# A change to a kernel

A Trainium2 kernel in raw Bass. Each change is traced through the code before it is run; then its result is given, and at the end why.

## The inputs

From the reference program:

~~~python
kernel_name = 'mk_lm_tower_d1_tok_ids2048_r4_fed445'
~~~

The reference program's inputs, by name, type and shape:

~~~text
x: int32 [16, 512]
L0_tok_weight: float32 [8000, 64]
L0_attn_Wq: float32 [512, 512]
L0_attn_bq: float32 [512]
L0_attn_Wk: float32 [512, 512]
L0_attn_bk: float32 [512]
L0_attn_Wv: float32 [512, 512]
L0_attn_bv: float32 [512]
L0_attn_Wo: float32 [512, 512]
L0_attn_bo: float32 [512]
L0_attn_spiral_weight: float32 [16]
L0_attn_helix_rotation: float32 [512]
L0_ffn_weight: float32 [512, 512]
L0_ffn_bias: float32 [512]
~~~

## The kernel

This version passes the check below. Parts that the changes do not touch are left out, as marked.

~~~python
from contextlib import ExitStack
import concourse.bass as bass
from concourse import mybir
ALU = mybir.AluOpType
ACT = mybir.ActivationFunctionType
AX_X = mybir.AxisListType.X
F32 = mybir.dt.float32
F32R = mybir.dt.float32r
BF16 = mybir.dt.bfloat16
I32 = mybir.dt.int32
U32 = mybir.dt.uint32
P = 128
B = 16
S = 512
E_DIM = 64
HEADS = 16
DH = S // HEADS
GH = 4
GROUPS = HEADS // GH
NT = S // P
STEPS = B * GROUPS
UNITS = GH * NT
DENSE_BANKS = 3
S2_BANKS = 2
AHEAD = 5
QK_ROWS = 3 * DH
QKM_ROWS = QK_ROWS + 2
EPS = 1e-5
FP8_RANGE = 448.0 * 0.8
MAGIC = 1.5 * 2.0 ** 23
DEN = 8
MID = [(0, 0, "v0"), (0, 1, "pq"), (0, 3, "pk"), (0, 4, "v1"), (0, 6, "v2"), (0, DEN, "den"), (0, 10, "v3"),
       (0, 12, "wo0"), (0, 13, "mt"), (0, 15, "wo1"),
       (1, 1, "pq"), (1, 2, "wo2"), (1, 4, "pk"), (1, 5, "wo3"), (1, 6, "mean"), (1, 7, "tu"), (1, DEN, "den"),
       (1, 9, "h0_0"), (1, 10, "h0_1"), (1, 11, "h0_2"), (1, 12, "mt"), (1, 13, "h0_3"), (1, 14, "aq"),
       (2, 0, "tr"), (2, 1, "ak"), (2, 3, "pq"), (2, 5, "pk"), (2, DEN, "den"), (2, 12, "mt"),
       (3, 1, "pq"), (3, 3, "pk"), (3, DEN, "den"), (3, 10, "av"), (3, 12, "mt")]
CENTER_AT = ((0, 14), (1, 1), (1, 4), (1, 7))
PREPARE = ("mean", "tu", "h0_0", "h0_1", "h0_2", "h0_3", "aq", "tr", "ak", "av")
WO = ("wo0", "wo1", "wo2", "wo3")
FIRST = [x for x in MID if x[2] not in WO and x[::2] != (0, "den")]
LAST = [x for x in MID if x[2] not in PREPARE and not (x[0] >= 2 and x[2] in ("pq", "pk")) and x[::2] != (3, "mt")]
PROLOGUE = [(0, 0, n) for n in ("mean", "tu", "h0_0", "h0_1", "h0_2", "h0_3", "aq", "tr", "ak")] + [
    (0, 0, "pq"), (0, 0, "pk"), (1, 0, "pq"), (1, 0, "pk"), (0, 0, "av"), (0, 0, "mt")]
EPILOGUE = [(0, 0, "den")] + [(0, 0, n) for n in WO]
ITEMS = {"prologue": PROLOGUE, "first": FIRST, "mid": MID, "last": LAST, "epilogue": EPILOGUE}
HI = ("pq", "pk", "mt", "tu", "tr", "aq", "ak", "av")
def bank_of(part, g, name):
    return [x[::2] for x in ITEMS[part]].index((g, name)) % DENSE_BANKS
def count(part, b, g, name, counts):
    def size(p, upto=None):
        return sum(1 for gg, _, n in ITEMS[p][:upto] if counts(p, gg, n))
    here = size(part, [x[::2] for x in ITEMS[part]].index((g, name)) + 1)
    if part == "prologue":
        return here
    if part == "first":
        return size("prologue") + here
    base = size("prologue") + size("first")
    if part == "mid":
        return base + (b - 1) * size("mid") + here
    base += (B - 2) * size("mid")
    return base + here if part == "last" else base + size("last") + here
def number(part, b, g, name):
    return count(part, b, g, name, lambda *x: True)
def hi_number(part, b, g, name):
    return count(part, b, g, name, lambda p, gg, n: n in HI)
def bank_number(part, b, g, name):
    bank = bank_of(part, g, name)
    return count(part, b, g, name, lambda p, gg, n: bank_of(p, gg, n) == bank)
def s2_bank(i):
    return 1 if i == UNITS - 1 and UNITS % S2_BANKS == 1 else i % S2_BANKS
def s2_back(i):
    return next(n for n in range(1, UNITS + 1) if s2_bank((i - n) % UNITS) == s2_bank(i))
def items_at(part, g, slot):
    return [n for gg, ss, n in ITEMS[part] if gg == g and ss == slot]
def for_batches(eng, body):
    body("first", 0, 0)
    with eng.Fori(0, (B - 2) // 2) as pair:
        b = eng.snap(pair * 2 + 1)
        body("mid", b, 1)
        body("mid", b + 1, 0)
    body("last", B - 1, 1)
def stand_alone(eng, sem):
    eng.sem_inc(sem, 1)
def attention_block(nc, d, xc_dram, stats):
    with ExitStack() as ctx:
        def sb(name, shape, dt=F32):
            return ctx.enter_context(nc.sbuf_tensor(name, shape, dt))
        def pb(name, shape):
            return ctx.enter_context(nc.psum_tensor(name, shape, F32))
        def sem(name):
            return ctx.enter_context(nc.semaphore(name))
        w_in = {n: sb(f"w_{n}", [P, NT, S]) for n in "qkv"}
        wo_hi, wo_lo = sb("wo_hi", [P, NT, S], F32R), sb("wo_lo", [P, NT, S], F32R)
        bq, bk, bv = sb("bq", [P, GROUPS]), sb("bk", [P, GROUPS]), sb("bv", [P, GROUPS])
        bo = sb("bo", [P, S])
        ones_mean = sb("ones_mean", [P, P])
        ones_den = sb("ones_den", [P, DH])
        ident = sb("ident", [P, P])
        q_stack = [sb(f"q_stack{g}", [P, GH, S], F32R) for g in range(GROUPS)]
        k_stack = [sb(f"k_stack{g}", [P, GH, S], F32R) for g in range(GROUPS)]
        q_hi, q_lo = sb("q_hi", [P, S], F32R), sb("q_lo", [P, S], F32R)
        k_hi, k_lo = sb("k_hi", [P, S], F32R), sb("k_lo", [P, S], F32R)
        v_sb = sb("v_sb", [P, NT, S])
        probs = sb("probs", [P, NT, GH, S])
        o_raw, o_sb = sb("o_raw", [P, S]), sb("o_sb", [P, S])
        o_hi, o_lo = sb("o_hi", [P, GROUPS, S], F32R), sb("o_lo", [P, GROUPS, S], F32R)
        h1 = sb("h1", [P, 2, S])
        xc = sb("xc", [P, 2, S])
        negmax = sb("negmax", [P, 2, NT, GH])
        m_parts = sb("m_parts", [DH + GH, S], F32R)
        ids = sb("ids", [P, NT], I32)
        emb = sb("emb", [P, NT, E_DIM])
        emb2 = sb("emb2", [P, NT, 2, E_DIM])
        cent2 = sb("cent2", [P, NT, 2, E_DIM])
        e_hi = [sb(f"e_hi{i}", [P, S], F32R) for i in range(2)]
        e_lo = [sb(f"e_lo{i}", [P, S], F32R) for i in range(2)]
        e_stk8 = [sb(f"e_stk8_{i}", [P, S], F32R) for i in range(2)]
        x_hi = sb("x_hi", [P, S], F32R)
        x_stk = sb("x_stk", [P, S], F32R)
        a_hi = {n: sb(f"a_hi_{n}", [P, S], F32R) for n in "qkv"}
        a_lo = {n: sb(f"a_lo_{n}", [P, S], F32R) for n in "qkv"}
        bn1, mv1 = sb("bn1", [P, NT, 6]), sb("mv1", [P, NT, 2])
# ... lines 124 to 131 left out
        wo_loaded = sem("wo_loaded")
        consts = sem("consts")
        pool_const = sem("pool_const")
        trig = sem("trig")
        trig_act = sem("trig_act")
# ... lines 137 to 167 left out
        def wait_done(eng, part, b, g, name):
            eng.wait_ge(dense_done[bank_of(part, g, name)], bank_number(part, b, g, name))
        wo_stage = probs[:, 0, :, :]
        L = S + GROUPS
        flat = probs[:, 1:4, :, :].rearrange("p a h n -> p (a h n)")
        def region(i):
            return flat[:, i * L:(i + 1) * L]
        rot, spiral, cosr, sinr, turn, red = (region(i) for i in range(6))
        bias_in = region(6)
        ROT_LOADS = 4
        LOADS = 7
        @block.sync
        def _(sp):
# ... lines 181 to 195 left out
            def load_ids(nb):
                sp.wait_ge(gathered, 16 * NT * nb)
                sp.dma_start(ids[:, :], d["ids"][nb]).then_inc(ids_loaded, 16)
            def stack_q(part, b, g, k, slot):
                sp.wait_ge(hi_ready, hi_number(part, b, g, "pq"))
                sp.dma_start(q_stack[slot][0:DH, :, :].bitcast(F32), q_hi[:, :].bitcast(F32)).then_inc(stack_loaded, 16)
                sp.dma_start(q_stack[slot][2 * DH:3 * DH, :, :].bitcast(F32), q_hi[:, :].bitcast(F32)).then_inc(stack_loaded, 16)
                wait_done(sp, part, b, g, "pq")
                sp.dma_start(q_stack[slot][DH:2 * DH, :, :].bitcast(F32), q_lo[:, :].bitcast(F32)).then_inc(stack_loaded, 16)
            def stack_k(part, b, g, k, slot):
                sp.wait_ge(hi_ready, hi_number(part, b, g, "pk"))
                sp.dma_start(k_stack[slot][0:DH, :, :].bitcast(F32), k_hi[:, :].bitcast(F32)).then_inc(stack_loaded, 16)
                sp.dma_start(k_stack[slot][DH:2 * DH, :, :].bitcast(F32), k_hi[:, :].bitcast(F32)).then_inc(stack_loaded, 16)
                wait_done(sp, part, b, g, "pk")
                sp.dma_start(k_stack[slot][2 * DH:3 * DH, :, :].bitcast(F32), k_lo[:, :].bitcast(F32)).then_inc(stack_loaded, 16)
            def max_rows(part, b, g, slot):
                sp.wait_ge(hi_ready, hi_number(part, b, g, "mt"))
                sp.dma_start(q_stack[slot][QK_ROWS:QK_ROWS + 1, :, :].bitcast(F32), m_parts[0:GH, :].bitcast(F32)).then_inc(m_loaded, 16)
                wait_done(sp, part, b, g, "mt")
                sp.dma_start(q_stack[slot][QK_ROWS + 1:QKM_ROWS, :, :].bitcast(F32), m_parts[DH:DH + GH, :].bitcast(F32)).then_inc(m_loaded, 16)
            def store_xc(pb_, st):
                sp.wait_ge(xc_ready, NT * pb_ + st + 1)
                sp.dma_start(xc_dram[pb_, st], xc[:, st % 2, :]).then_inc(xc_stored[st % 2], 16)
# ... lines 219 to 223 left out
            def batch(part, b, parity):
                for g in range(GROUPS):
                    has = [n for gg, _, n in ITEMS[part] if gg == g]
                    if g == 0 and part != "last":
                        load_ids(b + 1)
                    if g == 1 and part != "first":
                        store_xc(b - 1, 1)
                    if "pq" in has:
                        stack_q(part, b, g, 4 * b + g + 2, (g + 2) % GROUPS)
                    if "pk" in has:
                        stack_k(part, b, g, 4 * b + g + 2, (g + 2) % GROUPS)
                    if g == 1 and part != "first":
                        for st in range(2, NT):
                            store_xc(b - 1, st)
                    if "mt" in has:
                        max_rows(part, b, g, (g + 1) % GROUPS)
                    if g == 0 and part != "first":
                        store_xc(b - 1, 0)
# ... lines 242 to 247 left out
        def _(pe):
            def open_dense(part, b, g, name):
                n = bank_number(part, b, g, name)
                if not (isinstance(n, int) and n == 1):
                    pe.wait_ge(dense_done[bank_of(part, g, name)], n - 1)
                return ps_dense[bank_of(part, g, name)]
            def mean(ps_d, nb):
                pe.wait_ge(gathered, 16 * NT * (nb + 1))
                for tt in range(NT):
                    last = pe.matmul(ps_d[:, 0:E_DIM], ones_mean[:, :], emb[:, tt, :], start=(tt == 0), stop=(tt == NT - 1))
                last.then_inc(dense_full, 1)
            def turn_e(ps_d, nb, scaled):
                if not scaled:
                    pe.wait_ge(emb2_ready, nb + 1)
                else:
                    pe.wait_ge(ln1, 10 * (nb + 1))
                for tt in range(NT):
                    last = pe.transpose(ps_d[:, tt * P:(tt + 1) * P], emb2[:, tt, :, :].rearrange("p c e -> p (c e)"), ident[:, :])
                last.then_inc(dense_full, 1)
            def h0_rows(ps_d, nb, par, st):
                if st == 0:
                    pe.wait_ge(stk8_ready, 2 * (nb + 1))
                w = e_stk8[par][:, st * P:(st + 1) * P]
                pe.matmul(ps_d[:, :], w, e_hi[par][:, :], start=True, stop=False)
                pe.matmul(ps_d[:, :], w, e_lo[par][:, :], start=False, stop=True).then_inc(dense_full, 1)
            def make_a(ps_d, n):
                for jt in range(NT):
                    last = pe.matmul(ps_d[:, :], cent2[:, jt, :, :].rearrange("p c e -> p (c e)"), w_in[n][:, jt, :],
                                     start=(jt == 0), stop=(jt == NT - 1))
                last.then_inc(dense_full, 1)
            def project(ps_d, n, nb, g):
                pe.wait_ge(xtop_ready, nb + 1)
                pe.matmul(ps_d[:, :], a_hi[n][:, g * P:(g + 1) * P], x_stk[:, :], start=True, stop=False)
                pe.matmul(ps_d[:, :], a_lo[n][:, g * P:(g + 1) * P], x_stk[:, :], start=False, stop=True).then_inc(dense_full, 1)
            def project_v(ps_d, tt):
                w = x_stk[:, tt * P:(tt + 1) * P]
                pe.matmul(ps_d[:, :], w, a_hi["v"][:, :], start=True, stop=False)
                pe.matmul(ps_d[:, :], w, a_lo["v"][:, :], start=False, stop=True).then_inc(dense_full, 1)
            def turn_max(ps_d, k, g):
                pe.wait_ge(max_done, UNITS * (k + 1))
                for st in range(NT):
                    last = pe.transpose(ps_d[0:GH, st * P:(st + 1) * P], negmax[:, g % 2, st, :], ident[:, :])
                last.then_inc(dense_full, 1)
            def denominators(ps_d, k):
                pe.wait_ge(added, 3 * (k + 1))
                for j in range(GH):
                    last = pe.matmul(ps_d[j * DH:(j + 1) * DH, :], ones_den[:, :], probs[:, NT - 1, j, :], start=True, stop=True)
                last.then_inc(dense_full, 1)
            def out_proj(ps_d, pb_, par, st):
                if st == 0:
                    pe.wait_ge(olo_done, GROUPS * (pb_ + 1))
                w = e_stk8[par][:, st * P:(st + 1) * P]
                pe.matmul(ps_d[:, :], w, e_hi[par][:, :], start=True, stop=False)
                pe.matmul(ps_d[:, :], w, e_lo[par][:, :], start=False, stop=False)
                for c in range(NT):
                    pe.matmul(ps_d[:, :], o_hi[:, c, st * P:(st + 1) * P], wo_hi[:, c, :], start=False, stop=False)
                    pe.matmul(ps_d[:, :], o_hi[:, c, st * P:(st + 1) * P], wo_lo[:, c, :], start=False, stop=False)
                    last = pe.matmul(ps_d[:, :], o_lo[:, c, st * P:(st + 1) * P], wo_hi[:, c, :], start=False, stop=(c == NT - 1))
                last.then_inc(dense_full, 1)
            def scores_st(k, g, u, first):
                if u == 0:
                    pe.wait_ge(stack_loaded, 96 * (k + 1))
                if not (first and u < 2):
                    pe.wait_ge(max_done, UNITS * k + u - 1)
                j, st = u // NT, u % NT
                pe.matmul(ps_s1[:, u % 2, :], q_stack[g][0:QK_ROWS, j, st * P:(st + 1) * P], k_stack[g][0:QK_ROWS, j, :],
                          start=True, stop=True).then_inc(s1_full, 1)
            def scores_ts(k, g, i, first):
                if i == 0:
                    pe.wait_ge(m_loaded, 32 * (k + 1))
                back = s2_back(i)
                if not (first and i < back):
                    pe.wait_ge(exp_done, UNITS * k + i - back + 1)
                tt, j = i // GH, i % GH
                pe.matmul(ps_s2[:, s2_bank(i), :], k_stack[g][0:QKM_ROWS, j, tt * P:(tt + 1) * P], q_stack[g][0:QKM_ROWS, j, :],
                          start=True, stop=True).then_inc(s2_full, 1)
            def times_v(k, g, tt, first, part=None, b=None):
                pe.wait_ge(exp_done, UNITS * k + GH * (tt + 1))
                if g == 0:
                    wait_done(pe, part, b, 0, f"v{tt}")
                if tt == 0 and not first:
                    pe.wait_ge(raw_copied, k)
                for j in range(GH):
                    h = g * GH + j
                    last = pe.matmul(ps_o[j * DH:(j + 1) * DH, :], v_sb[:, tt, h * DH:(h + 1) * DH], probs[:, tt, j, :],
                                     start=(tt == 0), stop=(tt == NT - 1), skip_group_check=True)
                last.then_inc(pv_done, 1)
            def dense(part, b, parity, g, name):
                ps_d = open_dense(part, b, g, name)
                nb, npar = (0, 0) if part == "prologue" else (b + 1, 1 - parity)
                if name == "mean":
                    mean(ps_d, nb)
                elif name == "tu":
                    turn_e(ps_d, nb, False)
                elif name == "tr":
                    turn_e(ps_d, nb, True)
                elif name.startswith("h0_"):
                    h0_rows(ps_d, nb, npar, int(name[3]))
                elif name in ("aq", "ak", "av"):
                    if name == "aq":
                        wait_done(pe, part, b, 0 if part == "prologue" else 1, "mean")
                    make_a(ps_d, name[1])
                elif name in ("pq", "pk"):
                    if (part, g) == ("prologue", 0) or (part != "prologue" and g == 2):
                        wait_done(pe, part, b, 0 if part == "prologue" else {"pq": 1, "pk": 2}[name], "a" + name[1])
                        wait_done(pe, part, b, 0 if part == "prologue" else 2, "tr")
                    if part == "prologue":
                        project(ps_d, name[1], 0, g)
                    else:
                        project(ps_d, name[1], b + (g + 2) // GROUPS, (g + 2) % GROUPS)
                elif name[0] == "v":
                    project_v(ps_d, int(name[1]))
                elif name == "mt":
                    if part == "prologue" or (part != "last" and g == GROUPS - 1):
                        wait_done(pe, part, b, 0 if part == "prologue" else 3, "av")
                    turn_max(ps_d, 0 if part == "prologue" else GROUPS * b + g + 1, 0 if part == "prologue" else (g + 1) % GROUPS)
                elif name == "den":
                    denominators(ps_d, STEPS - 1 if part == "epilogue" else GROUPS * b + g - 1)
                else:
                    out_proj(ps_d, B - 1 if part == "epilogue" else b - 1, 1 if part == "epilogue" else 1 - parity, int(name[2]))
            pe.wait_ge(consts, 2)
            pe.wait_ge(pool_const, 2)
            for g, _, name in PROLOGUE:
                if name == "aq":
                    pe.wait_ge(w_ready, 2)
                if name == "mt":
                    for u in range(UNITS):
                        scores_st(0, 0, u, True)
                dense("prologue", 0, 0, g, name)
            pe.wait_ge(wo_ready, 2)
            pe.wait_ge(consts, 3)
            for u in range(AHEAD):
                scores_st(1, 1, u, False)
            def batch(part, b, parity):
                for g in range(GROUPS):
                    k = GROUPS * b + g
                    for i in range(UNITS):
                        for name in items_at(part, g, i):
                            dense(part, b, parity, g, name)
                        u = i + AHEAD
                        if u < UNITS and not (part == "last" and g + 1 >= GROUPS):
                            scores_st(k + 1, (g + 1) % GROUPS, u, False)
                        if u >= UNITS and not (part == "last" and g + 2 >= GROUPS):
                            scores_st(k + 2, (g + 2) % GROUPS, u - UNITS, False)
                        scores_ts(k, g, i, part == "first" and g == 0)
                        if i == 1 and not (part == "first" and g == 0):
                            times_v(k - 1, g - 1 if g else GROUPS - 1, NT - 1, False, part, b)
                        if i in (5, 9, 13):
                            times_v(k, g, (i - 5) // 4, part == "first" and g == 0, part, b)
            for_batches(pe, batch)
            times_v(STEPS - 1, GROUPS - 1, NT - 1, False)
            for g, _, name in EPILOGUE:
                dense("epilogue", B - 1, 1, g, name)
        @block.scalar
        def _(act):
            act.wait_ge(trig, 1)
            act.activation(cosr, cosr, ACT.Sin).then_inc(trig_act, 1)
            act.wait_ge(trig, 2)
            act.activation(sinr, sinr, ACT.Sin).then_inc(trig_act, 1)
            act.preload_act_table_set("natural_log_exp_and_others")
            def hi(part, b, g, name, out, bias=None):
                act.wait_ge(dense_full, number(part, b, g, name))
                src = ps_dense[bank_of(part, g, name)][0:out.shape[0], :]
                if bias is None:
                    act.copy(out, src).then_inc(hi_ready, 1)
                else:
                    act.activation(out, src, ACT.Identity, bias=bias).then_inc(hi_ready, 1)
            def dense(part, b, parity, g, name):
                nb, npar = (0, 0) if part == "prologue" else (b + 1, 1 - parity)
                if name in ("pq", "pk"):
                    gg = g if part == "prologue" else (g + 2) % GROUPS
                    kk = g if part == "prologue" else GROUPS * b + g + 2
                    if not (part == "prologue" and g == 0):
                        act.wait_ge(stack_loaded, 96 * kk)
                    out, bias = (q_hi, bq) if name == "pq" else (k_hi, bk)
                    hi(part, b, g, name, out[:, :], bias[:, gg:gg + 1])
                elif name == "tu":
                    hi(part, b, g, name, e_hi[npar][:, :])
                elif name == "tr":
                    if part != "prologue":
                        act.wait_ge(xtop_ready, nb)
                    hi(part, b, g, name, x_hi[:, :])
                elif name in ("aq", "ak", "av"):
                    hi(part, b, g, name, a_hi[name[1]][:, :])
                elif name == "mt":
                    if part != "prologue":
                        act.wait_ge(m_loaded, 32 * (GROUPS * b + g + 1))
                    hi(part, b, g, name, m_parts[0:GH, :])
                elif name[0] == "v":
                    tt = int(name[1])
                    if part != "first":
                        act.wait_ge(pv_done, NT * GROUPS * b - NT + tt + 1)
                    act.wait_ge(dense_full, number(part, b, g, name))
                    bank = bank_of(part, g, name)
                    act.copy(v_sb[:, tt, :], ps_dense[bank][:, :]).then_inc(dense_done[bank], 1)
                elif name == "den":
                    inverse_den(part, b, g)
            def inverse_den(part, b, g):
                k = STEPS - 1 if part == "epilogue" else GROUPS * b + g - 1
                if not (isinstance(k, int) and k == 0):
                    act.wait_ge(olo_done, k)
                act.wait_ge(dense_full, number(part, b, g, "den"))
                bank = bank_of(part, g, "den")
                act.activation(o_sb[:, :], ps_dense[bank][:, :], ACT.Ln).then_inc(dense_done[bank], 1)
                wait_done(act, part, b, g, "den")
                act.activation(o_sb[:, :], o_sb[:, :], ACT.Exp, scale=-1.0).then_inc(rden, 1)
            def rsqrt(nb):
                act.wait_ge(ln1, 10 * nb + 5)
                act.activation(ln1v[:, :], ve1[:, :], ACT.Ln).then_inc(rsq, 1)
                act.wait_ge(rsq, 2 * nb + 1)
                act.activation(y1[:, :], ln1v[:, :], ACT.Exp, scale=-0.5).then_inc(rsq, 1)
            def copy_raw(k, first):
                act.wait_ge(pv_done, NT * (k + 1))
                if not first:
                    act.wait_ge(o_scaled, k)
                act.copy(o_raw[:, :], ps_o[:, :]).then_inc(raw_copied, 1)
            def o_hi_part(part, b, g, k, gk):
                act.wait_ge(o_scaled, k + 1)
                if g == 1 and part in ("mid", "last"):
                    act.wait_ge(dense_full, number(part, b, 1, "wo3"))
                act.activation(o_hi[:, gk, :], o_sb[:, :], ACT.Identity, bias=bv[:, gk:gk + 1]).then_inc(ohi_done, 1)
            def center(pb_, st):
                act.wait_ge(ln2, 17 * pb_ + 4 * st + 3)
                act.wait_ge(xc_stored[st % 2], 16 + 16 * (NT // 2 * pb_ + st // 2))
                act.activation(xc[:, st % 2, :], h1[:, st % 2, :], ACT.Identity, bias=negm[:, st:st + 1]).then_inc(xc_ready, 1)
            def exp_unit(k, i, first):
                tt, j = i // GH, i % GH
                act.wait_ge(s2_full, UNITS * k + i + 1)
                if j == 0 and tt < NT - 1 and not first:
                    act.wait_ge(added, 3 * (k - 1) + tt + 1)
                act.activation(probs[:, tt, j, :], ps_s2[:, s2_bank(i), :], ACT.Exp).then_inc(exp_done, 1)
            for g, _, name in PROLOGUE:
                if name == "aq":
                    act.wait_ge(wo_loaded, 16)
                    act.copy(wo_hi[:, :, :], wo_stage).then_inc(wo_ready, 1)
                dense("prologue", 0, 0, g, name)
                if name == "h0_3":
                    rsqrt(0)
            def batch(part, b, parity):
                for g in range(GROUPS):
                    k = GROUPS * b + g
                    start = part == "first" and g == 0
                    for i in range(UNITS):
                        for name in items_at(part, g, i):
                            dense(part, b, parity, g, name)
                        if i == 3 and not start:
                            copy_raw(k - 1, part == "first" and g == 1)
                        if i == DEN + 2 and not start:
                            o_hi_part(part, b, g, k - 1, g - 1 if g else GROUPS - 1)
                        if g == 1 and i == 14 and part != "last":
                            rsqrt(b + 1)
                        if part != "first":
                            for st, at in enumerate(CENTER_AT):
                                if at == (g, i):
                                    center(b - 1, st)
                        exp_unit(k, i, start)
# ... lines 504 to 512 left out
        def _(dve):
            dve.memset(ones_mean[:, :], 1.0 / S).then_inc(consts, 1)
            dve.memset(ones_den[:, :], 1.0).then_inc(consts, 1)
            dve.wait_ge(rot_loaded, 16 * ROT_LOADS)
            two_pi = 6.283185307179586
# ... lines 518 to 521 left out
            def link(ins):
                chain[0] += 1
                ins.then_inc(trig_dve, 1)
                dve.wait_ge(trig_dve, chain[0])
# ... lines 526 to 537 left out
            def scale_weights():
                dve.wait_ge(trig_act, 2)
                dve.wait_ge(loaded, 16 * LOADS)
                for n, scale, bias, at in (("q", red, bq, 0), ("k", sinr, bk, GROUPS)):
                    dve.tensor_tensor(bias[:, :], bias_in[:, at:at + GROUPS], scale[:, S:L], ALU.mult)
                    dve.tensor_tensor(w_in[n][:, :, :], w_in[n][:, :, :],
                                      scale[:, 0:S].unsqueeze(1).to_broadcast([P, NT, S]), ALU.mult).then_inc(w_ready, 1)
            def lo(part, b, g, name, out, hi_tile, bias=None, rows=slice(0, P)):
                dve.wait_ge(hi_ready, hi_number(part, b, g, name))
                bank = bank_of(part, g, name)
                src = ps_dense[bank][rows, :]
                if bias is None:
                    dve.tensor_tensor(out, src, hi_tile.bitcast(F32), ALU.subtract).then_inc(dense_done[bank], 1)
                else:
                    dve.scalar_tensor_tensor(out, src, bias, hi_tile.bitcast(F32), ALU.add, ALU.subtract).then_inc(dense_done[bank], 1)
            def dense(part, b, parity, g, name):
                nb, npar = (0, 0) if part == "prologue" else (b + 1, 1 - parity)
                bank = bank_of(part, g, name)
                ps_d = ps_dense[bank]
                if name in ("pq", "pk"):
                    gg = g if part == "prologue" else (g + 2) % GROUPS
                    hi_t, lo_t, bias = (q_hi, q_lo, bq) if name == "pq" else (k_hi, k_lo, bk)
                    lo(part, b, g, name, lo_t[:, :], hi_t[:, :], bias[:, gg:gg + 1])
                elif name == "tu":
                    lo(part, b, g, name, e_lo[npar][:, :], e_hi[npar][:, :])
                elif name == "tr":
                    lo(part, b, g, name, x_stk[E_DIM:P, :], x_hi[E_DIM:P, :], rows=slice(E_DIM, P))
                elif name in ("aq", "ak", "av"):
                    lo(part, b, g, name, a_lo[name[1]][:, :], a_hi[name[1]][:, :])
                elif name == "mt":
                    lo(part, b, g, name, m_parts[DH:DH + GH, :], m_parts[0:GH, :], rows=slice(0, GH))
                elif name == "mean":
                    dve.wait_ge(dense_full, number(part, b, g, name))
                    dve.tensor_tensor(cent2[:, :, :, :], emb[:, :, :].unsqueeze(2).to_broadcast([P, NT, 2, E_DIM]),
                                      ps_d[:, 0:E_DIM].unsqueeze(1).unsqueeze(1).to_broadcast([P, NT, 2, E_DIM]),
                                      ALU.subtract).then_inc(dense_done[bank], 1)
                elif name.startswith("h0_"):
                    st = int(name[3])
                    dve.wait_ge(dense_full, number(part, b, g, name))
                    dve.bn_stats(bn1[:, st, :], ps_d[:, :]).then_inc(dense_done[bank], 1)
                    if st == NT - 1:
                        variance(part, b, g, nb)
                elif name in WO:
                    h1_rows(ps_d, bank, part, b, g, int(name[2]))
            def variance(part, b, g, nb):
                wait_done(dve, part, b, g, "h0_3")
                stand_alone(dve, dve_waited)
                for st in range(NT):
                    dve.bn_aggr(mv1[:, st, :], bn1[:, st, :]).then_inc(ln1, 1)
                dve.wait_ge(ln1, 10 * nb + 4)
                dve.tensor_scalar(ve1[:, :], mv1[:, :, 1], EPS, None, ALU.add).then_inc(ln1, 1)
            def newton(nb):
                dve.wait_ge(rsq, 2 * (nb + 1))
                dve.tensor_tensor(t1[:, :], y1[:, :], y1[:, :], ALU.mult).then_inc(ln1, 1)
                dve.wait_ge(ln1, 10 * nb + 6)
                dve.tensor_tensor(ln1v[:, :], t1[:, :], ve1[:, :], ALU.mult).then_inc(ln1, 1)
                dve.wait_ge(ln1, 10 * nb + 7)
                dve.tensor_scalar(t1[:, :], ln1v[:, :], -0.5, 1.5, ALU.mult, ALU.add).then_inc(ln1, 1)
                dve.wait_ge(ln1, 10 * nb + 8)
                dve.scalar_tensor_tensor(r8[:, :], y1[:, :], 0.125, t1[:, :], ALU.mult, ALU.mult).then_inc(ln1, 1)
                dve.wait_ge(ln1, 10 * nb + 9)
                dve.tensor_tensor(emb2[:, :, :, :], emb[:, :, :].unsqueeze(2).to_broadcast([P, NT, 2, E_DIM]),
                                  r8[:, :].unsqueeze(2).unsqueeze(2).to_broadcast([P, NT, 2, E_DIM]),
                                  ALU.mult).then_inc(ln1, 1)
            def row_max(k, g, u):
                dve.wait_ge(s1_full, UNITS * k + u + 1)
                j, st = u // NT, u % NT
                dve.tensor_reduce(negmax[:, g % 2, st, j:j + 1], ps_s1[:, u % 2, :], AX_X, ALU.max, negate=True).then_inc(max_done, 1)
            def scale_o(k):
                dve.wait_ge(rden, k + 1)
                dve.wait_ge(raw_copied, k + 1)
                dve.tensor_tensor(o_sb[:, :], o_raw[:, :], o_sb[:, :], ALU.mult).then_inc(o_scaled, 1)
            def o_lo_part(k, gk):
                dve.wait_ge(ohi_done, k + 1)
                dve.scalar_tensor_tensor(o_lo[:, gk, :], o_sb[:, :], bv[:, gk:gk + 1], o_hi[:, gk, :].bitcast(F32),
                                         ALU.add, ALU.subtract).then_inc(olo_done, 1)
            def h1_rows(ps_d, bank, part, b, g, st):
                pb_ = B - 1 if part == "epilogue" else b - 1
                if st:
                    centered_max(pb_, st - 1)
                dve.wait_ge(dense_full, number(part, b, g, f"wo{st}"))
                dve.tensor_tensor(h1[:, st % 2, :], ps_d[:, :], bo[:, :], ALU.add).then_inc(dense_done[bank], 1)
                wait_done(dve, part, b, g, f"wo{st}")
                dve.bn_stats(bn2[:, :], h1[:, st % 2, :]).then_inc(ln2, 1)
                dve.wait_ge(ln2, 17 * pb_ + 4 * st + 1)
                stand_alone(dve, dve_waited)
                dve.bn_aggr(mv2[:, st, 0:2], bn2[:, :]).then_inc(ln2, 1)
                dve.wait_ge(ln2, 17 * pb_ + 4 * st + 2)
                dve.tensor_scalar(negm[:, st:st + 1], mv2[:, st, 0:1], -1.0, None, ALU.mult).then_inc(ln2, 1)
            def centered_max(pb_, st):
                dve.wait_ge(xc_ready, NT * pb_ + st + 1)
                dve.tensor_reduce(mv2[:, st, 2:3], xc[:, st % 2, :], AX_X, ALU.max, apply_absolute_value=True).then_inc(ln2, 1)
            def keep_stats(pb_):
                dve.wait_ge(ln2, 17 * pb_ + 16)
                dve.tensor_copy(stats[:, bass.ds(12 * pb_, 12)], mv2[:, :, :].rearrange("p t c -> p (t c)")).then_inc(ln2, 1)
            for g, _, name in PROLOGUE:
                if name == "h0_0":
                    scale_weights()
                if name == "tu":
                    for slot in range(GROUPS):
                        last = dve.memset(k_stack[slot][QK_ROWS:QKM_ROWS, :, :].bitcast(F32), 1.0)
                    last.then_inc(consts, 1)
                if name == "av":
                    dve.wait_ge(wo_loaded, 16)
                    dve.wait_ge(wo_ready, 1)
                    dve.tensor_tensor(wo_lo[:, :, :], wo_stage, wo_hi[:, :, :].bitcast(F32), ALU.subtract).then_inc(wo_ready, 1)
                if name == "tr":
                    newton(0)
                if name == "mt":
                    for u in range(UNITS):
                        row_max(0, 0, u)
                dense("prologue", 0, 0, g, name)
            for u in range(AHEAD):
                row_max(1, 1, u)
            def batch(part, b, parity):
                for g in range(GROUPS):
                    k = GROUPS * b + g
                    start = part == "first" and g == 0
                    for i in range(UNITS):
                        u = i + AHEAD
                        if u < UNITS and not (part == "last" and g + 1 >= GROUPS):
                            row_max(k + 1, (g + 1) % GROUPS, u)
                        if u >= UNITS and not (part == "last" and g + 2 >= GROUPS):
                            row_max(k + 2, (g + 2) % GROUPS, u - UNITS)
                        for name in items_at(part, g, i):
                            dense(part, b, parity, g, name)
                        if i == DEN + 1 and not start:
                            scale_o(k - 1)
                        if i == DEN + 3 and not start:
                            o_lo_part(k - 1, g - 1 if g else GROUPS - 1)
                        if g == 1 and i == 15 and part != "last":
                            newton(b + 1)
                        if g == 1 and i == 8 and part != "first":
                            centered_max(b - 1, NT - 1)
                            keep_stats(b - 1)
            for_batches(dve, batch)
            scale_o(STEPS - 1)
            o_lo_part(STEPS - 1, GROUPS - 1)
            for st in range(NT):
                dense("epilogue", B - 1, 1, 0, f"wo{st}")
            centered_max(B - 1, NT - 1)
            keep_stats(B - 1)
        @block.gpsimd
        def _(pool):
            pool.memset(ident[:, :], 0.0).then_inc(pool_const, 1)
            pool.wait_ge(pool_const, 1)
            pool.affine_select(out=ident[:, :], in_=ident[:, :], compare_op=ALU.not_equal, fill=1.0, base=0,
                               pattern=[[-1, P]], channel_multiplier=1).then_inc(pool_const, 1)
            def gather(nb, first):
                pool.wait_ge(ids_loaded, 16 * (nb + 1))
                if not first:
                    pool.wait_ge(ln1, 10 * nb)
                    pool.wait_ge(emb2_ready, nb)
                    stand_alone(pool, pool_waited)
                for tt in range(NT):
                    pool.indirect_dma_start(emb[:, tt, :], None, d["table"],
                                            bass.IndirectOffsetOnAxis(ap=ids[:, tt:tt + 1].bitcast(U32), axis=0)).then_inc(gathered, 16)
            def double(part, b, nb, first):
                pool.wait_ge(gathered, 16 * NT * (nb + 1))
                if not first:
                    if part == "first":
                        pool.wait_ge(dense_full, number("prologue", 0, 0, "tr"))
                    else:
                        pool.wait_ge(dense_full, number("mid", b - 1, 2, "tr"))
                stand_alone(pool, pool_waited)
                pool.tensor_scalar(emb2[:, :, :, :], emb[:, :, :].unsqueeze(2).to_broadcast([P, NT, 2, E_DIM]),
                                   1.0, 0.0, ALU.mult, ALU.add).then_inc(emb2_ready, 1)
            def stack_e(part, b, g, nb, par):
                pool.wait_ge(hi_ready, hi_number(part, b, g, "tu"))
                stand_alone(pool, pool_waited)
                pool.tensor_scalar(e_stk8[par][0:E_DIM, :], e_hi[par][0:E_DIM, :].bitcast(F32), 0.125, 0.0,
                                   ALU.mult, ALU.add).then_inc(stk8_ready, 1)
                wait_done(pool, part, b, g, "tu")
                pool.wait_ge(stk8_ready, 2 * nb + 1)
                if part != "prologue":
                    pool.wait_ge(added, 3 * (GROUPS * b + 1))
                stand_alone(pool, pool_waited)
                pool.tensor_scalar(e_stk8[par][E_DIM:P, :], e_lo[par][E_DIM:P, :].bitcast(F32), 0.125, 0.0,
                                   ALU.mult, ALU.add).then_inc(stk8_ready, 1)
                pool.wait_ge(stk8_ready, 2 * (nb + 1))
            def stack_x(part, b, g, nb):
                pool.wait_ge(hi_ready, hi_number(part, b, g, "tr"))
                stand_alone(pool, pool_waited)
                pool.tensor_scalar(x_stk[0:E_DIM, :], x_hi[0:E_DIM, :].bitcast(F32), 1.0, 0.0,
                                   ALU.mult, ALU.add).then_inc(xtop_ready, 1)
            def add(k, a):
                pool.wait_ge(pv_done, NT * k + a + 2)
                if a:
                    pool.wait_ge(added, 3 * k + a)
                pool.tensor_tensor(probs[:, a + 1, :, :], probs[:, a, :, :], probs[:, a + 1, :, :], ALU.add).then_inc(added, 1)
            gather(0, True)
            double("prologue", 0, 0, True)
            stack_e("prologue", 0, 0, 0, 0)
            stack_x("prologue", 0, 0, 0)
            def batch(part, b, parity):
                for g in range(GROUPS):
                    k = GROUPS * b + g
                    if g == 2 and part != "last":
                        stack_x(part, b, g, b + 1)
                    if not (part == "first" and g == 0):
                        add(k - 1, 2)
                    if g == 1 and part != "last":
                        double(part, b, b + 1, False)
                    if g == 1 and part != "last":
                        stack_e(part, b, g, b + 1, 1 - parity)
                    add(k, 0)
                    add(k, 1)
                    if g == 0 and part != "last":
                        gather(b + 1, False)
            for_batches(pool, batch)
            add(STEPS - 1, 2)
def linear_block(nc, d, xc_dram, stats, out):
    with ExitStack() as ctx:
        def sb(name, shape, dt=F32):
            return ctx.enter_context(nc.sbuf_tensor("lin_" + name, shape, dt))
        def pb(name, shape, dt=F32):
            return ctx.enter_context(nc.psum_tensor("lin_" + name, shape, dt))
        def sem(name):
            return ctx.enter_context(nc.semaphore("lin_" + name))
        TILES = B * NT
        BUFS = 4
        wf = sb("wf", [P, NT, S])
        wf_y, wf_c = sb("wf_y", [P, NT, S]), sb("wf_c", [P, NT, S])
        wf_q = sb("wf_q", [P, NT, S], BF16)
        fb = sb("fb", [P, S])
        fb_r = sb("fb_r", [P, S])
        fb_h = sb("fb_h", [P, S], BF16)
        fb3 = sb("fb3", [3 * DH, S], BF16)
        sel3 = sb("sel3", [3 * DH, P], BF16)
        identb = sb("identb", [P, P], BF16)
        row = {n: sb(n, [P, TILES]) for n in ("f_ve", "f_ln", "f_y", "f_t", "f_t2", "f_r")}
        a_mean = sb("a_mean", [P, B, 2, NT])
        cur = sb("cur", [P, BUFS, 2, NT])
        am, amr = sb("am", [P, 2]), sb("amr", [P, 2])
        sc = sb("sc", [P, 8])
        x = [sb(f"x{i}", [P, NT, S]) for i in range(BUFS)]
        y = [sb(f"y{i}", [P, NT, S]) for i in range(2)]
        c = [sb(f"c{i}", [P, NT, S]) for i in range(2)]
        q = [sb(f"q{i}", [P, NT, S], BF16) for i in range(2)]
        qt = [sb(f"qt{i}", [P, NT, S], BF16) for i in range(2)]
        o = [sb(f"o{i}", [P, NT, S]) for i in range(2)]
        ps_t = pb("ps_t", [P, NT, 2 * S], BF16)
        ps_f = pb("ps_f", [P, NT, S])
        w_loaded, fb_loaded = sem("w_loaded"), sem("fb_loaded")
        x_loaded = [sem(f"x_loaded{i}") for i in range(BUFS)]
        f_const = sem("f_const")
        f_dve, f_act, f_pool = sem("f_dve"), sem("f_act"), sem("f_pool")
        wq_done = sem("wq_done")
        set_up = sem("set_up")
        scales_ready = sem("scales_ready")
        cur_ready = sem("cur_ready")
        y_ready = sem("y_ready")
        r_ready = sem("r_ready")
        masked = sem("masked")
        c_ready = sem("c_ready")
        rounded = sem("rounded")
        q_ready = sem("q_ready")
        turned = sem("turned")
        qt_ready = sem("qt_ready")
        f_full = sem("f_full")
        o_ready = sem("o_ready")
        stored = [sem(f"stored{i}") for i in range(2)]
        def iterations(eng, body):
            for it in range(4):
                body(it, it)
            with eng.Fori(1, B // 4 - 1) as four:
                i = eng.snap(four * 4)
                for m in range(4):
                    body(i + m, 4 + m, True)
            for it in range(B - 4, B + 2):
                body(it, it)
        def half(t, h):
            return t[:, h * NT // 2:(h + 1) * NT // 2, :]
        def stages(it, m, mid):
            return [(it - n if mid or 0 <= it - n < B else None) for n in range(3)]
        block = ctx.enter_context(nc.Block())
        @block.sync
        def _(sp):
            sp.dma_start(wf[:, :, :], d["wf"].rearrange("(t p) n -> p t n", p=P)).then_inc(w_loaded, 16)
            sp.dma_start(fb[:, :], d["fb_row"].partition_broadcast(P).rearrange("p a n -> p (a n)")).then_inc(fb_loaded, 16)
            def load(b, i, n):
                sp.dma_start(x[i][:, :, :], xc_dram[b].rearrange("t p n -> p t n")).then_inc(x_loaded[i], 16)
            load(0, 0, 0)
            load(1, 1, 0)
            def body(it, m, mid=False):
                a, _, cc = stages(it, m, mid)
                if mid or it + 2 < B:
                    if mid or it + 2 >= BUFS:
                        sp.wait_ge(o_ready, NT * (it - 1))
                    load(it + 2, (m + 2) % BUFS, 0)
                if cc is not None:
                    sp.wait_ge(o_ready, NT * (cc + 1))
                    sp.dma_start(out[cc].rearrange("(t p) n -> p t n", p=P), o[m % 2][:, :, :]).then_inc(stored[m % 2], 16)
# ... lines 831 to 864 left out
            def x_count(it, m):
                return (it - m % BUFS) * (16 // BUFS) + 16
# ... lines 867 to 870 left out
            def link(ins):
                steps[0] += 1
                ins.then_inc(f_dve, 1)
                dve.wait_ge(f_dve, steps[0])
# ... lines 875 to 899 left out
            def mask(out, src):
                return dve.tensor_scalar(out.bitcast(U32), src.bitcast(U32), 0x7F800000, None, ALU.bitwise_and)
            def shifter(out, src):
                return dve.tensor_scalar(out, src, 2.0 ** -6, 1.5 * 2.0 ** 20, ALU.max, ALU.mult)
# ... lines 904 to 956 left out
            def body(it, m, mid=False):
                a, _, _ = stages(it, m, mid)
                if a is not None:
                    for h in range(2):
                        pool.wait_ge(c_ready, 2 * it + h + 1)
                        pool.tensor_tensor(half(y[m % 2], h), half(y[m % 2], h), half(c[m % 2], h), ALU.add).then_inc(rounded, 1)
# ... lines 963 to 989 left out
def tower(nc, d, out):
    with ExitStack() as ctx:
        stats = ctx.enter_context(nc.sbuf_tensor("stats", [P, B * NT * 3], F32))
        xc_dram = nc.dram_tensor("xc_dram", (B, NT, P, S), F32, kind="Internal").ap()
        attention_block(nc, d, xc_dram, stats)
        linear_block(nc, d, xc_dram, stats, out)
def kernel(**inputs):
# ... lines 997 to 1001 left out
    def by_dim(v):
        return v.reshape((GROUPS, GH, DH) + v.shape[1:]).swapaxes(1, 2).reshape(v.shape)
    def cols(v):
        return v.reshape(GROUPS, P).T
# ... lines 1006 to 1017 left out
    d = {n[3:]: nc.dram_tensor(n, v.shape, mybir.dt.from_np(v.dtype), kind="ExternalInput").ap() for n, v in arrays.items()}
    out = nc.dram_tensor("out", (B, S, S), F32, kind="ExternalOutput").ap()
# ... lines 1020 to 1023 left out
~~~

## The check

Each version is built for the chip and then run in the instruction-level simulator with its race detector on. The run must end, and the outputs must be finite and agree with the reference within bounds. A version can fail by a data race, a semaphore race, a deadlock, NaN or inf, wrong values, a read of memory that it has not written, or a refusal by the build. The simulator fills memory that was never written with NaN and refuses most reads of bytes that still belong to an earlier tile.

## Change 1, to the kernel above

~~~diff
--- before.py
+++ after.py
@@ -32,8 +32,8 @@
 MID = [(0, 0, "v0"), (0, 1, "pq"), (0, 3, "pk"), (0, 4, "v1"), (0, 6, "v2"), (0, DEN, "den"), (0, 10, "v3"),
        (0, 12, "wo0"), (0, 13, "mt"), (0, 15, "wo1"),
        (1, 1, "pq"), (1, 2, "wo2"), (1, 4, "pk"), (1, 5, "wo3"), (1, 6, "mean"), (1, 7, "tu"), (1, DEN, "den"),
-       (1, 9, "h0_0"), (1, 10, "h0_1"), (1, 11, "h0_2"), (1, 12, "mt"), (1, 13, "h0_3"), (1, 14, "aq"),
-       (2, 0, "tr"), (2, 1, "ak"), (2, 3, "pq"), (2, 5, "pk"), (2, DEN, "den"), (2, 12, "mt"),
+       (1, 9, "aq"), (1, 10, "h0_0"), (1, 11, "h0_1"), (1, 12, "mt"), (1, 12, "h0_2"), (1, 13, "h0_3"), (1, 15, "ak"),
+       (2, 1, "tr"), (2, 3, "pq"), (2, 5, "pk"), (2, DEN, "den"), (2, 12, "mt"),
        (3, 1, "pq"), (3, 3, "pk"), (3, DEN, "den"), (3, 10, "av"), (3, 12, "mt")]
 CENTER_AT = ((0, 14), (1, 1), (1, 4), (1, 7))
 PREPARE = ("mean", "tu", "h0_0", "h0_1", "h0_2", "h0_3", "aq", "tr", "ak", "av")
@@ -349,7 +349,7 @@
                     make_a(ps_d, name[1])
                 elif name in ("pq", "pk"):
                     if (part, g) == ("prologue", 0) or (part != "prologue" and g == 2):
-                        wait_done(pe, part, b, 0 if part == "prologue" else {"pq": 1, "pk": 2}[name], "a" + name[1])
+                        wait_done(pe, part, b, 0 if part == "prologue" else 1, "a" + name[1])
                         wait_done(pe, part, b, 0 if part == "prologue" else 2, "tr")
                     if part == "prologue":
                         project(ps_d, name[1], 0, g)
@@ -375,7 +375,7 @@
                         scores_st(0, 0, u, True)
                 dense("prologue", 0, 0, g, name)
             pe.wait_ge(wo_ready, 2)
-            pe.wait_ge(consts, 3)
+            pe.wait_ge(pool_const, 2 + GROUPS)
             for u in range(AHEAD):
                 scores_st(1, 1, u, False)
             def batch(part, b, parity):
@@ -633,10 +633,6 @@
             for g, _, name in PROLOGUE:
                 if name == "h0_0":
                     scale_weights()
-                if name == "tu":
-                    for slot in range(GROUPS):
-                        last = dve.memset(k_stack[slot][QK_ROWS:QKM_ROWS, :, :].bitcast(F32), 1.0)
-                    last.then_inc(consts, 1)
                 if name == "av":
                     dve.wait_ge(wo_loaded, 16)
                     dve.wait_ge(wo_ready, 1)
@@ -726,6 +722,10 @@
                     pool.wait_ge(added, 3 * k + a)
                 pool.tensor_tensor(probs[:, a + 1, :, :], probs[:, a, :, :], probs[:, a + 1, :, :], ALU.add).then_inc(added, 1)
             gather(0, True)
+            pool.wait_ge(pool_const, 2)
+            for slot in range(GROUPS):
+                pool.memset(k_stack[slot][QK_ROWS:QKM_ROWS, :, :].bitcast(F32), 1.0).then_inc(pool_const, 1)
+            pool.wait_ge(pool_const, 2 + GROUPS)
             double("prologue", 0, 0, True)
             stack_e("prologue", 0, 0, 0, 0)
             stack_x("prologue", 0, 0, 0)
~~~

### Trace

1. Hunks in order.
 - MID: in g=1, `aq` moves from slot 14 to 9, `h0_0` to 10, `h0_1` to 11, `h0_2` to 12 behind `mt`, and `h0_3` stays at 13. `ak` moves from (2,1) to (1,15), and `tr` from (2,0) to (2,1). This touches the three `ps_dense` banks and the counts of `dense_full`, `hi_ready` and `dense_done`.
 - PE `dense`: the wait before the g=2 `pq`/`pk` now looks up `ak` under g=1.
 - PE: `consts >= 3` becomes `pool_const >= 2 + GROUPS`, which is 6.
 - DVE: four memsets of `k_stack[slot][96:98]` and one `consts` increment are removed.
 - Pool: the same four memsets follow `gather(0, True)`, each incrementing `pool_const`, with a wait for 2 before and for 6 after.

2. Lookups. `bank_of` and `count` use `.index((g, name))`. FIRST keeps (1,"ak"), so the new lookup exists for "first" and "mid". LAST drops PREPARE and has no g=2 `pq`/`pk`, so it never asks. The prologue uses g=0. `items_at` returns list order and slots rise within each g, so list order is execution order on PE, ACT and DVE.

3. Mid banks. g0 holds indices 0-9. Then `pq`10, `wo2`11, `pk`12, `wo3`13, `mean`14, `tu`15, `den`16, `aq`17, `h0_0`18, `h0_1`19, `mt`20, `h0_2`21, `h0_3`22, `ak`23, `tr`24, `pq`25, `pk`26. The total stays 34. Predecessors on the same bank: `aq` (bank 2) after `mean`, `h0_0` (0) after `tu`, `h0_1` (1) after `den`, `mt` (2) after `aq`, `h0_2` (0) after `h0_0`, `h0_3` (1) after `h0_1`, `ak` (2) after `mt`, `tr` (0) after `h0_2`. `open_dense` waits for `n - 1`, so each bank is drained before its next matmul. That ordering also serialises the ACT and DVE increments of one `dense_done`.

4. Can PE deadlock with DVE? In slot i, PE runs items before scores, while DVE runs `row_max` before items. A PE item must therefore not need a DVE item of its own slot. Slot 12 is the crowded one: `mt` needs `aq` (slot 9), `h0_2` needs `h0_0` (slot 10), and `turn_max` needs `max_done` through unit 15 of k+1, which is `row_max` at slot 10. `aq` at slot 9 needs `mean` (slot 6). `ak` needs `mt` from slot 12. None is in its own slot.

5. First batch. FIRST has 29 items: `mean`9, `tu`10, `den`11, `aq`12, `h0_0`13, `h0_1`14, `mt`15, `h0_2`16, `h0_3`17, `ak`18, `tr`19. `mt` reuses bank 0 after `aq`, `h0_2` reuses bank 1 after `h0_0`, `ak` reuses bank 0 after `mt`, and `tr` reuses bank 1 after `h0_2`. All predecessors lie in earlier slots. LAST is unchanged by the edit, since every moved item is filtered out of it.

6. Does Pool `double` at b=1 wait on the right number? It uses `number("mid", 0, 2, "tr")`, which is prologue + 29 - 34 + 25 = prologue + 20. The real first `tr` is index 19, so prologue + 20. The two agree because all five omitted items still precede `tr`.

7. Statistics chain. `h0_3` at slot 13 runs `variance` and takes `ln1` to 10nb+5. ACT `rsqrt` is at slot 14. DVE slot 15 now runs `ak`'s `lo` first and then `newton(b + 1)`. ACT's `ak` needs only PE's `ak`, which needs `cent2` and its bank, not `newton`. PE `tr` at (2,1) waits `ln1 >= 10(nb+1)`, the last `newton` step. No cycle forms. `h0_0` still waits `stk8_ready`, and the `tu` that feeds it is at slot 7.

8. Is `a_hi["q"]` overwritten while read? Its last old reader is `pq` at (1,1). ACT waits for `aq`'s `dense_full`, posted by a later matmul, and the Trainium skill's tensor engine page says matmuls complete in program order. For `a_hi["k"]` the last old reader is `pk` at (1,4), ahead of `ak` at (1,15). `a_lo` is written after `hi_ready`, hence later still. The new values are first read at (2,3) and (2,5), behind `wait_done` for `aq` and `ak`. `cent2` is still written by `mean` before `aq`, and `av` at (3,10) precedes the next `mean`.

9. x path. `tr` at (2,1) comes after every old `x_stk` reader. Pool `stack_x` waits `hi_ready` for `tr`, and `project` waits `xtop_ready` plus `tr` done. Pool holds `add(k-1, 2)` behind `stack_x`. Does that starve ACT? `exp_unit` first needs that add at i=8 and `den` needs it at slot 8, while `tr` is at slot 1. Exp units 0 and 4 need adds 0 and 1, queued in g=1 before `stack_x`. `times_v` tt=3 follows `tr` in PE slot 1, and `tr` does not depend on it.

10. ACT and DVE around slots 9-11: DVE slot 9 runs `aq`'s `lo` and then `scale_o`. ACT's `aq` at slot 9 precedes `o_hi_part` at 10, which waits for `o_scaled`. This is forward only. SP stacks and `max_rows` compute `hi_number` from the same lists, and ACT is the only incrementer of `hi_ready`.

11. Ones rows. Does any reader of `k_stack[*][96:98]` come before the memset? `scores_st` reads rows 0:96 only. `scores_ts` reads 0:98 and appears only inside `batch`, after `pool_const >= 6`. The count is ident 1, `affine_select` 2, four memsets 6. PE passes only after all four complete. SP's stack DMAs write rows 0:32, 32:64 and 64:96, disjoint from the memset. A Pool fp32 memset in SBUF starting at partition 96 meets no prohibition, as it touches no PSUM.

12. Could the early PE wait for `pool_const` 2 be met by a memset? Pool waits for 2 before issuing the memsets, so counts 1 and 2 belong to the ident chain. The memsets increment from one engine to disjoint bytes, and both waits on them ask for the full total.

13. Prologue liveness. Pool gets past its wait for 6 on its own work; PE `tu` then waits for `double`. `gather(0)` needs only `ids_loaded`. The removed DVE block carried no wait. `consts` keeps two increments, and the printed waits ask for at most 2; a `consts` user in the omitted lines cannot be checked.

14. Weighing. No printed line yields a cycle, stale operand or ambiguous count. The riskiest new accesses are `scores_ts` reading Pool's ones rows, closed by `pe.wait_ge(pool_const, 2 + GROUPS)`, and `pk` reading the earlier `ak`, closed by its `wait_done` under g=1. The forecast is a pass; the remaining doubt is in unseen lines.

Verdict before the run: it passes the check (chance of passing: 88 in 100).

### Result

The version passed the check.

## Why change 1 passed

A near version failed with a data race:

~~~text
RaceCondition: Serialization hazard (Pool instruction with Q7 core 6 writing SBUF partitions 96-111 then Pool instruction with Q7 core 0 writing SBUF partitions 96-111): the earlier instruction is Pool instruction #7 and engine Pool is only synchronized with Pool instructions through #5 when the current instruction issues; two Q7 cores both reading, or both writing, the same 16 SBUF partitions at the same time can corrupt data and hang the Pool engine (seen on trn2 hardware). Make the Pool engine wait for the earlier instruction's completion before it issues the current one.
Earlier instruction:
[cut]
~~~

From that version to this one:

~~~diff
--- before.py
+++ after.py
@@ -33,6 +33,6 @@
        (0, 12, "wo0"), (0, 13, "mt"), (0, 15, "wo1"),
        (1, 1, "pq"), (1, 2, "wo2"), (1, 4, "pk"), (1, 5, "wo3"), (1, 6, "mean"), (1, 7, "tu"), (1, DEN, "den"),
-       (1, 9, "h0_0"), (1, 10, "h0_1"), (1, 11, "h0_2"), (1, 12, "mt"), (1, 13, "h0_3"), (1, 14, "aq"),
-       (2, 0, "tr"), (2, 1, "ak"), (2, 3, "pq"), (2, 5, "pk"), (2, DEN, "den"), (2, 12, "mt"),
+       (1, 9, "aq"), (1, 10, "h0_0"), (1, 11, "h0_1"), (1, 12, "mt"), (1, 12, "h0_2"), (1, 13, "h0_3"), (1, 15, "ak"),
+       (2, 1, "tr"), (2, 3, "pq"), (2, 5, "pk"), (2, DEN, "den"), (2, 12, "mt"),
        (3, 1, "pq"), (3, 3, "pk"), (3, DEN, "den"), (3, 10, "av"), (3, 12, "mt")]
 CENTER_AT = ((0, 14), (1, 1), (1, 4), (1, 7))
@@ -350,5 +350,5 @@
                 elif name in ("pq", "pk"):
                     if (part, g) == ("prologue", 0) or (part != "prologue" and g == 2):
-                        wait_done(pe, part, b, 0 if part == "prologue" else {"pq": 1, "pk": 2}[name], "a" + name[1])
+                        wait_done(pe, part, b, 0 if part == "prologue" else 1, "a" + name[1])
                         wait_done(pe, part, b, 0 if part == "prologue" else 2, "tr")
                     if part == "prologue":
@@ -723,4 +723,5 @@
                 pool.tensor_tensor(probs[:, a + 1, :, :], probs[:, a, :, :], probs[:, a + 1, :, :], ALU.add).then_inc(added, 1)
             gather(0, True)
+            pool.wait_ge(pool_const, 2)
             for slot in range(GROUPS):
                 pool.memset(k_stack[slot][QK_ROWS:QKM_ROWS, :, :].bitcast(F32), 1.0).then_inc(pool_const, 1)
~~~

The place most likely to break is the hand-over between the Pool engine's own instructions. `affine_select` writes all of `ident` from partition 0, so Q7 core 6 writes partitions 96-111. Each new memset writes `k_stack[slot][QK_ROWS:QKM_ROWS]`, which starts at partition 96. In that instruction, cores are counted from the operand's start, so core 0 writes there. The bytes are different tensors', but two cores then write the same 16 partitions.

The message decides this rule; the Trainium skill's GPSIMD page supports its basis, that consecutive Pool instructions are no barrier between cores. The near version's message names core 6, then core 0, on partitions 96-111, with Pool synchronized only through #5. The earlier instruction #7 is likely the `affine_select`, and the later one likely the first memset. In the near version, no printed wait before the first `k_stack` memset covers the completion of `affine_select`: the `pool_const` wait for 1 covers only the memset of `ident`, and `ids_loaded` is a DMA count.

`pool.wait_ge(pool_const, 2)` before the loop waits for exactly that completion. The four memsets share one start partition, so the same core serves those rows each time. `pool.wait_ge(pool_const, 2 + GROUPS)` then separates them from `double`, whose 128-partition write brings core 6 back. The old kernel ran these memsets on DVE, so the pair did not exist.

On a chip. No chip run of this version is shown, and a pass in the simulator leaves that open.

The trace in hindsight. The forecast was right, but its reasons miss the main risk. Step 12 quotes the wait for 2 only as protection of the semaphore count, and step 11 clears the partition-96 memset only for PSUM and disjoint rows. Neither asks which Q7 core writes partitions 96-111. The recounts hold: 34 items in MID, 29 in FIRST, `tr` at prologue + 20, six `pool_const` increments. Steps 3 to 9 soundly close the reordering, and step 11 the first read of the ones rows. Step 13 left a `consts` user in omitted lines open; the pass shows none that stops the simulated run.

To carry over. When a memset moves to the Pool engine with an operand that does not start at partition 0, work out which Q7 core serves each 16 partitions in it and in its Pool neighbours.
